# A change to a kernel

A Trainium2 kernel in Tile for eight cores. Each change is traced through the code before it is run; then its result is given, and at the end why.

## The inputs

From the reference program:

~~~python
kernel_name = 'mk_cond_seq_d2_seqx_r8_4e9589'
~~~

The reference program's inputs, by name, type and shape, before any split over the cores:

~~~text
x: bfloat16 [16, 128, 144]
cond_1152: bfloat16 [16, 144]
L0_cond_w_adaln: bfloat16 [144, 864]
L0_cond_b_adaln: bfloat16 [864]
L0_cond_w_qkv: bfloat16 [144, 432]
L0_cond_b_qkv: bfloat16 [432]
L0_cond_w_proj: bfloat16 [144, 144]
L0_cond_b_proj: bfloat16 [144]
L0_cond_w_gate: bfloat16 [144, 4]
L0_cond_w1: bfloat16 [4, 144, 576]
L0_cond_b1: bfloat16 [4, 576]
L0_cond_w2: bfloat16 [4, 576, 144]
L0_cond_b2: bfloat16 [4, 144]
L1_cond_ln1_w: bfloat16 [144]
L1_cond_ln1_b: bfloat16 [144]
L1_cond_wq: bfloat16 [144, 144]
L1_cond_wk: bfloat16 [144, 144]
L1_cond_wv: bfloat16 [144, 144]
L1_cond_wo: bfloat16 [144, 144]
L1_cond_wo_b: bfloat16 [144]
L1_cond_ln2_w: bfloat16 [144]
L1_cond_ln2_b: bfloat16 [144]
L1_cond_fc1_w: bfloat16 [144, 576]
L1_cond_fc1_b: bfloat16 [576]
L1_cond_fc2_w: bfloat16 [576, 144]
L1_cond_fc2_b: bfloat16 [144]
L1_cond_ada_w: bfloat16 [144, 864]
L1_cond_ada_b: bfloat16 [864]
~~~

## The kernel

This version passes the check below.

~~~python
import concourse.bass as bass
from concourse import mybir
from concourse.masks import make_identity
F32 = mybir.dt.float32
HF = mybir.dt.float16
BF16 = mybir.dt.bfloat16
U32 = mybir.dt.uint32
I32 = mybir.dt.int32
AF = mybir.ActivationFunctionType
OP = mybir.AluOpType
AX = mybir.AxisListType
C = 144
HC = 72
T = 128
NH = 16
HD = 9
NB = 2
def input_shard_spec():
    return {
        "x": (("core_a", "core_b", "hbm"), None, None),
        "cond_1152": (("core_a", "core_b", "hbm"), None),
    }
def ap_of(ap, dims, extra=0):
    return bass.AP(tensor=ap.tensor, offset=ap.offset + extra, ap=[list(ap.ap[0])] + [list(d) for d in dims])
def kernel(tc, ins, outs):
    nc = tc.nc
    x = ins["x"][:]
    cond = ins["cond_1152"][:]
    out = outs[0][:]
    I = {k: v[:] for k, v in ins.items()}
    with tc.sbuf_pool(name="const", bufs=1) as cp, tc.sbuf_pool(name="work", bufs=1) as wp_, tc.psum_pool(
        name="psum", bufs=1
    ) as pp:
        ctr = [0]
        BANKS = {"0": 4, "1": 2, "x": 1, "w": 1}
        def ps(tag, dtype=F32):
            tag = str(tag)
            return pp.tile([128, 512 if dtype == F32 else 1024], dtype, name=f"ps{tag}", tag=f"ps{tag}", bufs=BANKS[tag])
        def st(shape, dtype, name):
            return wp_.tile(shape, dtype, name=name, tag=name)
        phase = {"last": None, "insts": []}
        def order(inst, prev):
            tc.add_manual_dep(inst.ins, prev.ins.name,
                              mybir.DependencyInfo(mybir.DependencyClass.NoSync, mybir.DependencyReason.DATA), reason="act table order")
        def act_phase(set_name):
            p = nc.scalar.preload_act_table_set(set_name)
            for i in phase["insts"]:
                order(p, i)
            phase["insts"] = []
            phase["last"] = p
        def act_fn(o, i, f, **kw):
            r = nc.scalar.activation(o, i, f, **kw)
            order(r, phase["last"])
            phase["insts"].append(r)
            return r
        SET_EXP = "natural_log_exp_and_others"
        act_phase(SET_EXP)
        cT = cp.tile([HC, NB, 2], BF16, name="cT")
        xin = cp.tile([128, NB, C], BF16, name="xin")
        nc.sync.dma_start(out=cT[:], in_=cond.rearrange("b (k p) -> p b k", p=HC), allow_slow_non_contiguous=True)
        nc.sync.dma_start(out=xin[:], in_=x.rearrange("b t c -> t b c"))
        warm_src = cp.tile([128, 256], BF16, name="warm_src")
        nc.vector.memset(warm_src[:], 0.0)
        def warm(n):
            p = ps("w")
            for _ in range(n):
                nc.tensor.matmul(p[:, 0:256], warm_src[:, 0:128], warm_src[:], start=True, stop=True)
        def load_w(name, cols, eng, w, bias=None, wtile=None, off=0):
            t = wtile if wtile is not None else cp.tile([HC + 1, 2, cols], BF16, name=name)
            n = w.shape[-1]
            eng.dma_start(out=t[0:HC, :, off:off + n], in_=w.rearrange("(k p) n -> p k n", p=HC))
            if bias is not None:
                eng.dma_start(out=t[HC:HC + 1, 1, off:off + n], in_=bias.unsqueeze(0))
            return t
        wada = [None, None]
        wada[0] = load_w("wada0", 6 * C, nc.sync, I["L0_cond_w_adaln"], I["L0_cond_b_adaln"])
        wqkv = [None, None]
        wqkv[0] = load_w("wqkv0", 3 * C, nc.sync, I["L0_cond_w_qkv"], I["L0_cond_b_qkv"])
        sT = cp.tile([HC + 1, 2, NB], HF, name="sT")
        nc.vector.memset(sT[:], 1.0)
        th = cp.tile([HC, NB, 2], F32, name="th")
        act_fn(th[:], cT[:], AF.Exp, scale=-1.0)
        ident = cp.tile([128, 128], HF, name="ident")
        make_identity(nc, ident[:])
        ones1 = cp.tile([128, 1], F32, name="ones1")
        nc.gpsimd.memset(ones1[:], 1.0)
        epst = []
        for L, e in ((0, 1e-6), (1, 1e-5)):
            t = cp.tile([128, 1], F32, name=f"eps{L}")
            nc.gpsimd.memset(t[:], e)
            epst.append(t)
        wqkp = [cp.tile([128, 2, 2 * NH, 32], BF16, name=f"wqkp{L}") for L in range(2)]
        nc.gpsimd.memset(wqkp[0][:].bitcast(F32), 0.0)
        def pad_qk(L, engs):
            for k in range(2):
                r = HC + (k if L == 0 else 0)
                f = engs[k].copy if engs[k] is nc.scalar else engs[k].tensor_copy
                f(wqkp[L][0:r, k, :, 0:HD], wqkv[L][0:r, k, 0:2 * C].rearrange("p (h d) -> p h d", d=HD))
        nident = cp.tile([128, 128], HF, name="nident")
        sel = cp.tile([128, 128], BF16, name="sel")
        nc.gpsimd.memset(sel[:], 0.0)
        nc.gpsimd.memset(sel[0:1, :], 1.0)
        eix = cp.tile([128, 4], F32, name="eix")
        nc.gpsimd.iota(eix[:], [[1, 4]], base=0, channel_multiplier=0, allow_small_or_imprecise_dtypes=True)
        hT, oT, vaug, lg8 = [], [], [], []
        for b in range(NB):
            t = cp.tile([128, 2, T], HF, name=f"hT{b}")
            nc.gpsimd.memset(t[64:128, :, :], 0.0)
            nc.gpsimd.memset(t[64:HC + 1, 1, :], 1.0)
            hT.append(t)
            t = cp.tile([HC + 1, 2, T], HF, name=f"oT{b}")
            nc.gpsimd.memset(t[64:HC + 1, 1, :], 1.0)
            oT.append(t)
            t = cp.tile([128, NH, HD + 1], HF, name=f"vaug{b}")
            nc.gpsimd.memset(t[:, :, HD:HD + 1], 1.0)
            vaug.append(t)
            t = cp.tile([128, 8], F32, name=f"lg8{b}")
            nc.gpsimd.memset(t[:], -3.0e38)
            lg8.append(t)
        lnw = cp.tile([HC, 4, 2], BF16, name="lnw")
        for i, n in enumerate(["ln1_w", "ln1_b", "ln2_w", "ln2_b"]):
            nc.gpsimd.dma_start(out=lnw[:, i, :], in_=I["L1_cond_" + n].rearrange("(k p) -> p k", p=HC), allow_slow_non_contiguous=True)
        nc.gpsimd.memset(wqkp[1][:].bitcast(F32), 0.0)
        wada[1] = load_w("wada1", 6 * C, nc.sync, I["L1_cond_ada_w"], I["L1_cond_ada_b"])
        wo = [None, None]
        wo[0] = load_w("wo0", C, nc.sync, I["L0_cond_w_proj"], I["L0_cond_b_proj"])
        wg = cp.tile([HC, 2, 4], BF16, name="wg")
        nc.sync.dma_start(out=wg[:], in_=I["L0_cond_w_gate"].rearrange("(k p) n -> p k n", p=HC))
        w1 = cp.tile([HC + 1, 2, 4, 576], BF16, name="w1")
        for k in range(2):
            nc.sync.dma_start(out=w1[0:HC, k], in_=I["L0_cond_w1"][:, k * HC:(k + 1) * HC, :].rearrange("e p h -> p e h"))
        nc.sync.dma_start(out=w1[HC:HC + 1, 1], in_=I["L0_cond_b1"].unsqueeze(0))
        w1r = cp.tile([HC + 1, 2, 4, 64], BF16, name="w1r")
        for k in range(2):
            nc.gpsimd.tensor_copy(w1r[0:HC + k, k], w1[0:HC + k, k, :, 512:576])
        w2 = cp.tile([128, 4, 4, C], BF16, name="w2")
        nc.sync.dma_start(out=w2[:].rearrange("p e j c -> p e (j c)"),
                          in_=I["L0_cond_w2"][:, 0:512, :].rearrange("e (p j) c -> p e (j c)", j=4))
        w2s = cp.tile([128, 4, C], BF16, name="w2s")
        nc.gpsimd.memset(w2s[:].bitcast(F32), 0.0)
        for e in range(4):
            o = 64 * (e % 2)
            nc.sync.dma_start(out=w2s[o:o + 64, e, :], in_=I["L0_cond_w2"][e, 512:576, :])
        b2r = cp.tile([128, 4, C], BF16, name="b2r")
        nc.gpsimd.memset(b2r[:].bitcast(F32), 0.0)
        nc.sync.dma_start(out=b2r[0:1, :, :], in_=I["L0_cond_b2"].unsqueeze(0))
        wqkv[1] = cp.tile([HC + 1, 2, 3 * C], BF16, name="wqkv1")
        for i, n in enumerate(["wq", "wk", "wv"]):
            load_w("wqkv1", 0, nc.sync, I["L1_cond_" + n], None, wqkv[1], i * C)
        wo[1] = load_w("wo1", C, nc.sync, I["L1_cond_wo"], I["L1_cond_wo_b"])
        fc1 = cp.tile([HC + 1, 2, 640], BF16, name="fc1")
        nc.gpsimd.memset(fc1[:, :, 576:640], 0.0)
        load_w("fc1", 640, nc.sync, I["L1_cond_fc1_w"], I["L1_cond_fc1_b"], fc1, 0)
        fc2 = cp.tile([128, 5, C], BF16, name="fc2")
        nc.gpsimd.memset(fc2[64:128, 4, :], 0.0)
        nc.sync.dma_start(out=fc2[:, 0:4, :], in_=I["L1_cond_fc2_w"][0:512].rearrange("(j p) c -> p j c", p=128))
        nc.sync.dma_start(out=fc2[0:64, 4, :], in_=I["L1_cond_fc2_w"][512:576])
        fb2 = cp.tile([128, C], BF16, name="fb2")
        nc.gpsimd.memset(fb2[:], 0.0)
        nc.sync.dma_start(out=fb2[0:1, :], in_=I["L1_cond_fc2_b"].unsqueeze(0))
        G = [[None] * NB for _ in range(2)]
        wog = [[None] * NB for _ in range(2)]
        AB = [cp.tile([HC, 4, 2, NB], F32, name=f"ab{L}") for L in range(2)]
        def cond_mod(L, ns=(0, 1)):
            p = ps("x")
            ab = AB[L]
            mt = p[0:HC, 0:16].rearrange("p (v c b) -> p v c b", v=4, c=2)
            for n in ns:
                for vi, v in ((2 * n, 3 * n), (2 * n + 1, 3 * n + 1)):
                    for c in range(2):
                        col = v * C + c * HC
                        nc.tensor.matmul(mt[:, vi, c, :], wada[L][0:HC, 0, col:col + HC], sT[0:HC, 0, :], start=True, stop=False)
                        nc.tensor.matmul(mt[:, vi, c, :], wada[L][:, 1, col:col + HC], sT[:, 1, :], start=False, stop=True)
            n0, n1 = ns[0], ns[-1] + 1
            mt2 = p[0:HC, 0:16].rearrange("p (n s cb) -> p n s cb", n=2, s=2)[:, n0:n1]
            abv = ab.rearrange("p (n s) c b -> p n s (c b)", s=2)[:, n0:n1]
            if L == 0 and n0 == 0:
                nc.vector.tensor_copy(abv[:, :, 0], mt2[:, :, 0])
                nc.vector.tensor_scalar(abv[:, :, 1], mt2[:, :, 1], 1.0, None, OP.add)
            else:
                nc.scalar.copy(abv[:, :, 0], mt2[:, :, 0])
                nc.scalar.activation(abv[:, :, 1], mt2[:, :, 1], AF.Identity, bias=ones1[0:HC])
            if L == 1:
                for n in ns:
                    lw = lnw[:, 2 * n, :].unsqueeze(2).to_broadcast([HC, 2, NB])
                    lb = lnw[:, 2 * n + 1, :].unsqueeze(2).to_broadcast([HC, 2, NB])
                    tmp = cp.tile([HC, 2, NB], F32, name=f"lnt{n}")
                    nc.gpsimd.tensor_tensor(tmp[:], ab[:, 2 * n + 1], lb, OP.mult)
                    nc.gpsimd.tensor_tensor(ab[:, 2 * n], ab[:, 2 * n], tmp[:], OP.add)
                    nc.gpsimd.tensor_tensor(ab[:, 2 * n + 1], ab[:, 2 * n + 1], lw, OP.mult)
        def cond_gate(L, b, tag="x"):
            p = ps(tag)
            lh0 = sT[0:HC, 0, b:b + 1].to_broadcast([HC, 128])
            lh1 = sT[:, 1, b:b + 1].to_broadcast([HC + 1, 128])
            for gi, v in enumerate([2, 5]):
                o = p[:, gi * C:(gi + 1) * C]
                nc.tensor.matmul(o, lh0, wada[L][0:HC, 0, v * C:(v + 1) * C], start=True, stop=False)
                nc.tensor.matmul(o, lh1, wada[L][:, 1, v * C:(v + 1) * C], start=False, stop=True)
            g = cp.tile([128, 2, C], F32, name=f"G{L}{b}")
            nc.scalar.copy(g[:].rearrange("p a c -> p (a c)"), p[:, 0:2 * C])
            G[L][b] = g
            wg_ = cp.tile([HC + 1, 2, C], HF, name=f"wog{L}{b}")
            for k in range(2):
                r = HC + k
                nc.gpsimd.tensor_tensor(wg_[0:r, k], wo[L][0:r, k], g[0:r, 0, :], OP.mult)
            wog[L][b] = wg_
        lnmv = [None] * NB
        lnrs = [None] * NB
        lnxn = [None] * NB
        lnp = [None] * NB
        xcur = [xin[:, b, :] for b in range(NB)]
        def ln_stats(b):
            stats = st([128, 6], F32, f"bst{b}")
            nc.vector.bn_stats(stats[:], xcur[b])
            mv = st([128, 2], F32, f"mv{b}")
            nc.vector.bn_aggr(mv[:], stats[:])
            lnmv[b] = mv
        def ln_rs_act(L, b):
            lv = st([128, 1], F32, f"lv{b}")
            rs = st([128, 1], F32, f"rs{b}")
            act_fn(lv[:], lnmv[b][:, 1:2], AF.Ln, bias=epst[L][:])
            act_fn(rs[:], lv[:], AF.Exp, scale=-0.5)
            lnrs[b] = rs
        def run(*gens):
            gens = list(gens)
            while gens:
                for g in list(gens):
                    try:
                        next(g)
                    except StopIteration:
                        gens.remove(g)
        def ln_rs_dve(L, b):
            eps = 1e-6 if L == 0 else 1e-5
            mv = lnmv[b]
            rs = st([128, 1], F32, f"rs{b}")
            v = st([128, 1], F32, f"nv{b}")
            vh = st([128, 1], F32, f"nvh{b}")
            y0 = st([128, 1], F32, f"ny0{b}")
            y1 = st([128, 1], F32, f"ny1{b}")
            t0 = st([128, 1], F32, f"nt0{b}")
            t1 = st([128, 1], F32, f"nt1{b}")
            nc.vector.tensor_scalar(v[:], mv[:, 1:2], eps, None, OP.add)
            yield
            nc.vector.tensor_scalar(vh[:], mv[:, 1:2], eps, -0.5, OP.add, OP.mult)
            yield
            nc.vector.tensor_scalar(y0[:].bitcast(I32), v[:].bitcast(I32), -0.5, float(0x5F3759DF), OP.mult, OP.add)
            yield
            nc.vector.scalar_tensor_tensor(t0[:], y0[:], vh[:], y0[:], OP.mult, OP.mult)
            yield
            nc.vector.scalar_tensor_tensor(y1[:], t0[:], 1.5, y0[:], OP.add, OP.mult)
            yield
            nc.vector.scalar_tensor_tensor(t1[:], y1[:], vh[:], y1[:], OP.mult, OP.mult)
            yield
            nc.vector.scalar_tensor_tensor(rs[:], t1[:], 1.5, y1[:], OP.add, OP.mult)
            yield
            lnrs[b] = rs
        def x1_ln_dve(L, b):
            x1_add(L, b)
            yield
            stats = st([128, 6], F32, f"bst{b}")
            nc.vector.bn_stats(stats[:], xcur[b])
            yield
            mv = st([128, 2], F32, f"mv{b}")
            nc.vector.bn_aggr(mv[:], stats[:])
            lnmv[b] = mv
            yield
            yield from ln_rs_dve(L, b)
            ln_xn(b)
        def ln_xn(b):
            xn = st([128, C], HF, f"xn{b}")
            nc.vector.tensor_scalar(xn[:], xcur[b], lnmv[b][:, 0:1], lnrs[b][:], OP.subtract, OP.mult)
            lnxn[b] = xn
        def ln_T(b):
            p = ps(b, HF)
            for c in range(2):
                nc.tensor.transpose(p[0:HC, c * T:(c + 1) * T], lnxn[b][:, c * HC:(c + 1) * HC], ident[:])
            lnp[b] = p
        def ln_mod(L, n, b, second="dve"):
            p = lnp[b]
            A, B = AB[L][:, 2 * n + 1], AB[L][:, 2 * n]
            nc.vector.tensor_scalar(hT[b][0:HC, 0, :], p[0:HC, 0:T], A[:, 0, b:b + 1], B[:, 0, b:b + 1], OP.mult, OP.add)
            if second == "act":
                nc.scalar.activation(hT[b][0:HC, 1, :], p[0:HC, T:2 * T], AF.Identity, scale=A[:, 1, b:b + 1], bias=B[:, 1, b:b + 1])
            else:
                nc.vector.tensor_scalar(hT[b][0:HC, 1, :], p[0:HC, T:2 * T], A[:, 1, b:b + 1], B[:, 1, b:b + 1], OP.mult, OP.add)
        qT = [None] * NB
        kT = [None] * NB
        sc = [None] * NB
        mx = [None] * NB
        pe = [None] * NB
        def qk(L, b, which, eng):
            dst = st([128, 4, T], HF, f"qk{which}{b}")
            p = ps(b)
            for g in range(4):
                for k in range(2):
                    w = wqkp[L][:, k, NH * which + 4 * g:NH * which + 4 * g + 4, :].rearrange("p h d -> p (h d)")
                    nc.tensor.matmul(p[:, g * T:(g + 1) * T], w, hT[b][:, k, :], start=(k == 0), stop=(k == 1))
            d = dst[:].rearrange("p g t -> p (g t)")
            if eng == "act":
                nc.scalar.copy(d, p[:])
            else:
                nc.vector.tensor_copy(d, p[:])
            (qT if which == 0 else kT)[b] = dst
        vp = [None] * NB
        def v_evac(b):
            nc.scalar.copy(vaug[b][:, :, 0:HD], vp[b][:, 0:C].rearrange("p (h d) -> p h d", d=HD))
        def vproj(L, b, evac=True, tag=None):
            r1 = HC + 1 if L == 0 else HC
            p = ps(b if tag is None else tag)
            for k in range(2):
                r = HC if k == 0 else r1
                nc.tensor.matmul(p[:, 0:C], hT[b][0:r, k, :], wqkv[L][0:r, k, 2 * C:3 * C], start=(k == 0), stop=(k == 1))
            vp[b] = p
            if evac:
                v_evac(b)
        def s_alloc(b):
            sc[b] = [None] * 4
            mx[b] = st([128, 4, 4], HF, f"mx{b}")
            pe[b] = st([128, 4, 4 * T], HF, f"P{b}")
        def s_mm(b, rs, tag=None):
            for r in rs:
                sc[b][r] = ps(b if r < 2 else 0)
            for g in range(4):
                for r in rs:
                    nc.tensor.matmul(sc[b][r][:, g * T:(g + 1) * T], qT[b][32 * r:32 * r + 32, g, :], kT[b][32 * r:32 * r + 32, g, :],
                                     start=True, stop=True)
        def s_max(b, r):
            nc.vector.tensor_reduce(mx[b][:, r, :], sc[b][r][:].rearrange("p (g k) -> p g k", k=T), AX.X, OP.max)
        def st_mm(b, rs):
            for g in range(4):
                for r in rs:
                    nc.tensor.matmul(sc[b][r][:, g * T:(g + 1) * T], kT[b][32 * r:32 * r + 32, g, :], qT[b][32 * r:32 * r + 32, g, :],
                                     start=(g == 0), stop=False, skip_group_check=True)
            for r in rs:
                for g in range(4):
                    nc.tensor.matmul(sc[b][r][:, g * T:(g + 1) * T], mx[b][:, r, g:g + 1].to_broadcast([128, 128]), nident[:],
                                     start=False, stop=True, skip_group_check=True)
        def s_exp(b, r):
            act_fn(pe[b][:, r, :], sc[b][r][:], AF.Exp, scale=1.0 / 3.0)
        pvp = [None] * NB
        ot = [None] * NB
        t2 = [None] * NB
        prj = [None] * NB
        def pv(b):
            p = ps(b)
            for r in range(4):
                for g in range(4):
                    h = 4 * g + r
                    nc.tensor.matmul(p[:, h * 10:(h + 1) * 10], pe[b][:, r, g * T:(g + 1) * T], vaug[b][:, h, :], start=True, stop=True)
            pvp[b] = p
        def o_norm(b):
            v = pvp[b][:, 0:160].rearrange("p (h d) -> p h d", d=10)
            rc = st([128, NH, 1], F32, f"rc{b}")
            nc.vector.reciprocal(rc[:], v[:, :, HD:HD + 1])
            o = st([128, NH, HD], HF, f"o{b}")
            nc.vector.tensor_tensor(o[:], v[:, :, 0:HD], rc[:].to_broadcast([128, NH, HD]), OP.mult)
            ot[b] = o
        def o_T(b):
            of = ot[b][:].rearrange("p h d -> p (h d)")
            p2 = ps(b, HF)
            for c in range(2):
                nc.tensor.transpose(p2[0:HC, c * T:(c + 1) * T], of[:, c * HC:(c + 1) * HC], ident[:])
            t2[b] = p2
        def o_evac(b):
            nc.scalar.copy(oT[b][0:HC].rearrange("p c t -> p (c t)"), t2[b][0:HC, 0:2 * T])
        def proj(L, b):
            p3 = ps(b)
            for k in range(2):
                r = HC + k
                nc.tensor.matmul(p3[:, 0:C], oT[b][0:r, k, :], wog[L][b][0:r, k, :], start=(k == 0), stop=(k == 1))
            prj[b] = p3
        def x1_add(L, b):
            x1 = st([128, C], F32, f"x1_{L}{b}")
            nc.vector.tensor_tensor(x1[:], xcur[b], prj[b][:, 0:C], OP.add)
            xcur[b] = x1[:]
        rp = [None] * NB
        cw = [None] * NB
        acc = [None] * NB
        hm = [None] * NB
        def router_mm(b):
            p = ps("x")
            for k in range(2):
                nc.tensor.matmul(p[:, 0:4], hT[b][0:HC, k, :], wg[:, k, :], start=(k == 0), stop=(k == 1))
            rp[b] = p
        def router(b):
            nc.vector.tensor_copy(lg8[b][:, 0:4], rp[b][:, 0:4])
            yield
            top = st([128, 8], F32, f"top{b}")
            idx = st([128, 8], U32, f"idx{b}")
            nc.vector.max_with_indices(top[:], idx[:], lg8[b][:])
            yield
            d = st([128, 1], F32, f"d{b}")
            nc.vector.tensor_tensor(d[:], top[:, 0:1], top[:, 1:2], OP.subtract)
            yield
            th_ = st([128, 1], F32, f"thd{b}")
            act_fn(th_[:], d[:], AF.Tanh, scale=0.5)
            yield
            idf = st([128, 2], F32, f"idf{b}")
            nc.vector.tensor_copy(idf[:], idx[:, 0:2])
            yield
            g1 = st([128, 1], F32, f"g1{b}")
            g2 = st([128, 1], F32, f"g2{b}")
            nc.vector.tensor_scalar(g1[:], th_[:], 0.5, 0.5, OP.mult, OP.add)
            yield
            nc.vector.tensor_scalar(g2[:], th_[:], -0.5, 0.5, OP.mult, OP.add)
            yield
            c1 = st([128, 4], F32, f"c1{b}")
            c2 = st([128, 4], F32, f"c2{b}")
            c = st([128, 4], F32, f"cw{b}")
            nc.vector.tensor_scalar(c1[:], eix[:], idf[:, 0:1], g1[:], OP.is_equal, OP.mult)
            yield
            nc.vector.tensor_scalar(c2[:], eix[:], idf[:, 1:2], g2[:], OP.is_equal, OP.mult)
            yield
            nc.vector.tensor_tensor(c[:], c1[:], c2[:], OP.add)
            cw[b] = c
            yield
        def m1(b, e, tag=None):
            if hm[b] is None:
                hm[b] = st([128, 18, T], BF16, f"hm{b}")
            n = 4 if e < 4 else 2
            p = ps(b if tag is None else tag)
            for i in range(n):
                for k in range(2):
                    r = HC + k
                    if e < 4:
                        w = w1[0:r, k, e, 0:512].rearrange("p (m j) -> p j m", j=4)[:, i, :]
                    else:
                        w = w1r[0:r, k, 2 * i:2 * i + 2, :].rearrange("p e m -> p (e m)")
                    nc.tensor.matmul(p[:, i * T:(i + 1) * T], w, hT[b][0:r, k, :], start=(k == 0), stop=(k == 1))
            act_fn(hm[b][:, 4 * e:4 * e + n, :].rearrange("p j t -> p (j t)"), p[:, 0:n * T], AF.Gelu_apprx_tanh)
        accs = [[None] * 4 for _ in range(NB)]
        def m2(b, e, tag):
            p = ps(tag)
            accs[b][e] = p
            nc.tensor.matmul(p[:, 0:C], sel[:], b2r[:, e, :], start=True, stop=False)
            for j in range(4):
                nc.tensor.matmul(p[:, 0:C], hm[b][:, 4 * e + j, :], w2[:, e, j, :], start=False, stop=False)
            nc.tensor.matmul(p[:, 0:C], hm[b][:, 16 + e // 2, :], w2s[:, e, :], start=False, stop=True)
        def comb(b, e):
            src = accs[b][e][:, 0:C]
            a_ = st([128, C], F32, f"acc{b}{e}")
            if e == 0:
                nc.vector.tensor_scalar(a_[:], src, cw[b][:, e:e + 1], None, OP.mult)
            else:
                nc.vector.scalar_tensor_tensor(a_[:], src, cw[b][:, e:e + 1], acc[b][:], OP.mult, OP.add)
            acc[b] = a_
        def x2_add(b):
            t = st([128, C], F32, f"mg{b}")
            nc.vector.tensor_tensor(t[:], acc[b][:], G[0][b][:, 1, :], OP.mult)
            yield
            x2 = st([128, C], F32, f"x2{b}")
            nc.vector.tensor_tensor(x2[:], t[:], xcur[b], OP.add)
            xcur[b] = x2[:]
            yield
        fc2g = [None] * NB
        fb2g = [None] * NB
        def fold_fc2(b):
            f = cp.tile([128, 5, C], BF16, name=f"fc2g{b}")
            nc.gpsimd.tensor_tensor(f[:], fc2[:], G[1][b][:, 1, :].unsqueeze(1).to_broadcast([128, 5, C]), OP.mult)
            fb = cp.tile([128, C], BF16, name=f"fb2g{b}")
            nc.gpsimd.tensor_tensor(fb[:], fb2[:], G[1][b][:, 1, :], OP.mult)
            fc2g[b], fb2g[b] = f, fb
        hl = [None] * NB
        f1p = {}
        def f1_act(b, i):
            j, n = ((0, 4), (4, 1))[i]
            act_fn(hl[b][:, j:j + n, :].rearrange("p j t -> p (j t)"), f1p[b, i][:, 0:n * T], AF.Gelu)
        def f1(b, i, act=True):
            if i == 0:
                hl[b] = st([128, 5, T], BF16, f"hl{b}")
            j, n = ((0, 4), (4, 1))[i]
            p = f1p[b, i] = ps(b)
            for c in range(n):
                for k in range(2):
                    r = HC + k
                    nc.tensor.matmul(p[:, c * T:(c + 1) * T], fc1[0:r, k, (j + c) * 128:(j + c + 1) * 128], hT[b][0:r, k, :],
                                     start=(k == 0), stop=(k == 1))
            if act:
                f1_act(b, i)
        yout = cp.tile([128, NB, C], BF16, name="yout")
        def f2(b):
            p = ps(b)
            nc.tensor.matmul(p[:, 0:C], sel[:], fb2g[b][:], start=True, stop=False)
            for j in range(5):
                nc.tensor.matmul(p[:, 0:C], hl[b][:, j, :], fc2g[b][:, j, :], start=False, stop=(j == 4))
            nc.vector.tensor_tensor(yout[:, b, :], xcur[b], p[:, 0:C], OP.add)
        def attn_tail(L):
            a, c = 0, 1
            if L == 0:
                s_mm(c, [0, 1])
                cond_gate(1, 0)
                st_mm(a, [0, 1])
            else:
                vproj(L, c, False, "x")
                st_mm(a, [0, 1])
                s_mm(c, [0, 1])
                v_evac(c)
            s_max(c, 0)
            s_max(c, 1)
            s_exp(a, 0)
            s_exp(a, 1)
            cond_gate(L, 1)
            st_mm(a, [2, 3])
            s_exp(a, 2)
            s_exp(a, 3)
            s_mm(c, [2, 3])
            s_max(c, 2)
            s_max(c, 3)
            st_mm(c, [0, 1])
            s_exp(c, 0)
            warm(1)
            pv(a)
            s_exp(c, 1)
            o_norm(a)
            st_mm(c, [2, 3])
            s_exp(c, 2)
            o_T(a)
            o_evac(a)
            s_exp(c, 3)
            cond_mod(L, (1,))
            proj(L, a)
            x1_add(L, a)
            warm(2)
            pv(c)
            ln_stats(a)
            ln_rs_act(L, a)
            if L == 0:
                cond_mod(1, (0,))
            warm(4)
            o_norm(c)
            ln_xn(a)
            o_T(c)
            o_evac(c)
            ln_T(a)
            ln_mod(L, 1, a)
            proj(L, c)
            x1_add(L, c)
            ln_stats(c)
            ln_rs_act(L, c)
            act_phase(SET_G[L])
            ln_xn(c)
        SET_G = {0: "gelu_apprx_tanh_and_others", 1: "gelu_and_others"}
        with tc.manual_schedule(engines={mybir.EngineType.PE, mybir.EngineType.Activation, mybir.EngineType.DVE}):
            warm(14)
            nc.vector.tensor_scalar(th[:], th[:], 1.0, None, OP.add)
            nc.vector.reciprocal(th[:], th[:])
            nc.vector.tensor_tensor(sT[0:HC].rearrange("p k b -> p b k"), th[:], cT[:], OP.mult)
            ln_stats(0)
            ln_stats(1)
            ln_rs_act(0, 0)
            ln_rs_act(0, 1)
            ln_xn(0)
            cond_mod(0, (0,))
            ln_xn(1)
            pad_qk(0, [nc.scalar, nc.scalar])
            warm(3)
            ln_T(0)
            ln_mod(0, 0, 0)
            warm(1)
            ln_T(1)
            ln_mod(0, 0, 1)
            nc.vector.tensor_scalar(nident[:], ident[:], -1.0, None, OP.mult)
            warm(1)
            qk(0, 0, 0, "act")
            qk(0, 0, 1, "dve")
            vproj(0, 0)
            qk(0, 1, 0, "act")
            qk(0, 1, 1, "act")
            s_alloc(0)
            s_alloc(1)
            s_mm(0, range(4))
            for r in range(4):
                s_max(0, r)
            vproj(0, 1)
            cond_gate(0, 0)
            attn_tail(0)
            pad_qk(1, [nc.gpsimd, nc.gpsimd])
            m1(0, 0)
            router_mm(0)
            m1(0, 4)
            m1(0, 1)
            rt = router(0)
            for _ in range(3):
                next(rt)
            m1(0, 2)
            ln_T(1)
            next(rt)
            ln_mod(0, 1, 1)
            for _ in rt:
                pass
            m1(0, 3, 1)
            m2(0, 0, 0)
            m1(1, 0)
            m2(0, 1, 0)
            comb(0, 0)
            comb(0, 1)
            router_mm(1)
            m2(0, 2, 0)
            comb(0, 2)
            m1(1, 4)
            m2(0, 3, 0)
            comb(0, 3)
            rt = router(1)
            m1(1, 1, 0)
            def lnchain():
                yield from x2_add(0)
                ln_stats(0)
                yield
                yield from ln_rs_dve(1, 0)
                ln_xn(0)
            m1(1, 2, 0)
            for _ in range(4):
                next(rt)
            m1(1, 3)
            act_phase(SET_EXP)
            m2(1, 0, "x")
            m2(1, 1, "w")
            def rest():
                yield from rt
                comb(1, 0)
                yield
                comb(1, 1)
                yield
            run(lnchain(), rest())
            m2(1, 2, "x")
            m2(1, 3, "w")
            ln_T(0)
            ln_mod(1, 0, 0)
            comb(1, 2)
            comb(1, 3)
            qk(1, 0, 0, "act")
            for _ in x2_add(1):
                pass
            ln_stats(1)
            qk(1, 0, 1, "act")
            vproj(1, 0)
            ln_rs_act(1, 1)
            ln_xn(1)
            s_alloc(0)
            s_alloc(1)
            warm(2)
            s_mm(0, range(4))
            s_max(0, 0)
            warm(2)
            ln_T(1)
            ln_mod(1, 0, 1)
            warm(5)
            s_max(0, 1)
            s_max(0, 2)
            s_max(0, 3)
            qk(1, 1, 0, "act")
            qk(1, 1, 1, "act")
            attn_tail(1)
            fold_fc2(0)
            fold_fc2(1)
            every = [cp.tile([64, 8, 2 * C], BF16, name=f"every{b}") for b in range(NB)]
            with tc.collective(replica_groups=[list(range(8))], shared_outs=[e[:] for e in every], sems=2) as cc:
                f1(0, 0, False)
                f1(0, 1, False)
                warm(2)
                ln_T(1)
                ln_mod(1, 1, 1, "dve")
                f1_act(0, 0)
                f1_act(0, 1)
                warm(3)
                f1(1, 0)
                f1(1, 1)
                f2(0)
                inc = cc.remote_dma_broadcast_einops(every[0][:], yout[:, 0, :], remote_sem=cc.sems[0], repeat="R (q t) f -> S q R (t f)", sizes={"t": 2})
                f2(1)
                cc.remote_dma_broadcast_einops(every[1][:], yout[:, 1, :], remote_sem=cc.sems[1], repeat="R (q t) f -> S q R (t f)", sizes={"t": 2})
                for b in range(NB):
                    cc.wait_inc(cc.sems[b], inc, acquire=[every[b][:]])
                    nc.sync.dma_start(out=out.rearrange("(r b) (q t) c -> b q r (t c)", b=NB, t=2)[b], in_=every[b][:])
~~~

## The check

Each version is built for the chip and then run in the instruction-level simulator with its race detector on. The run must end, and the outputs must be finite and agree with the reference within bounds. A version can fail by a data race, a semaphore race, a deadlock, NaN or inf, wrong values, a read of memory that it has not written, or a refusal by the build. The simulator fills memory that was never written with NaN and refuses most reads of bytes that still belong to an earlier tile. Tile gives a tile its slot at its first write; tiles of one tag take their slots in the order in which the code first writes them, while other ready work may be reordered; a deadlock over slots is found when the kernel is built. The race detector takes semaphore waits and drains, with what follows from them, as order. Queue order serves between TensorE's matmuls and transposes, except in the row-tile case below; on another engine it does not order a compute instruction's write after an earlier compute instruction's read, whatever the distance. It also counts as data races, when nothing orders them, two engines on one PSUM bank and 32-partition quadrant, reads included; two matmuls from different row tiles of one tiling mode into one bank and quadrant; and two Pool instructions in which different Q7 cores both read or both write the same 16 partitions, the cores being counted from each operand's start partition. A wait on an engine's compute instruction covers its earlier compute instructions. Most reads of SBUF or PSUM bytes last written under another tensor's name are refused, padding included.

## Change 1, to the kernel above

~~~diff
--- before.py
+++ after.py
@@ -131,19 +131,17 @@
             nc.sync.dma_start(out=w1[0:HC, k], in_=I["L0_cond_w1"][:, k * HC:(k + 1) * HC, :].rearrange("e p h -> p e h"))
         nc.sync.dma_start(out=w1[HC:HC + 1, 1], in_=I["L0_cond_b1"].unsqueeze(0))
         w1r = cp.tile([HC + 1, 2, 4, 64], BF16, name="w1r")
-        for k in range(2):
-            nc.gpsimd.tensor_copy(w1r[0:HC + k, k], w1[0:HC + k, k, :, 512:576])
-        w2 = cp.tile([128, 4, 4, C], BF16, name="w2")
-        nc.sync.dma_start(out=w2[:].rearrange("p e j c -> p e (j c)"),
+        w2 = cp.tile([128, 4, 6, C], BF16, name="w2")
+        nc.gpsimd.memset(w2[:, :, 4:6, :].bitcast(F32), 0.0)
+        nc.sync.dma_start(out=w2[:, :, 0:4, :].rearrange("p e j c -> p e (j c)"),
                           in_=I["L0_cond_w2"][:, 0:512, :].rearrange("e (p j) c -> p e (j c)", j=4))
-        w2s = cp.tile([128, 4, C], BF16, name="w2s")
-        nc.gpsimd.memset(w2s[:].bitcast(F32), 0.0)
         for e in range(4):
             o = 64 * (e % 2)
-            nc.sync.dma_start(out=w2s[o:o + 64, e, :], in_=I["L0_cond_w2"][e, 512:576, :])
-        b2r = cp.tile([128, 4, C], BF16, name="b2r")
-        nc.gpsimd.memset(b2r[:].bitcast(F32), 0.0)
-        nc.sync.dma_start(out=b2r[0:1, :, :], in_=I["L0_cond_b2"].unsqueeze(0))
+            nc.sync.dma_start(out=w2[o:o + 64, e, 4, :], in_=I["L0_cond_w2"][e, 512:576, :])
+        nc.sync.dma_start(out=w2[0:1, :, 5, :], in_=I["L0_cond_b2"].unsqueeze(0))
+        def w1r_copy():
+            for k in range(2):
+                nc.gpsimd.tensor_copy(w1r[0:HC + k, k], w1[0:HC + k, k, :, 512:576])
         wqkv[1] = cp.tile([HC + 1, 2, 3 * C], BF16, name="wqkv1")
         for i, n in enumerate(["wq", "wk", "wv"]):
             load_w("wqkv1", 0, nc.sync, I["L1_cond_" + n], None, wqkv[1], i * C)
@@ -221,6 +219,10 @@
             act_fn(lv[:], lnmv[b][:, 1:2], AF.Ln, bias=epst[L][:])
             act_fn(rs[:], lv[:], AF.Exp, scale=-0.5)
             lnrs[b] = rs
+        def ln_rs(L, b):
+            rs = st([128, 1], F32, f"rs{b}")
+            nc.gpsimd.tensor_scalar(rs[:], lnmv[b][:, 1:2], 1e-6 if L == 0 else 1e-5, -0.5, OP.add, OP.pow)
+            lnrs[b] = rs
         def run(*gens):
             gens = list(gens)
             while gens:
@@ -229,43 +231,6 @@
                         next(g)
                     except StopIteration:
                         gens.remove(g)
-        def ln_rs_dve(L, b):
-            eps = 1e-6 if L == 0 else 1e-5
-            mv = lnmv[b]
-            rs = st([128, 1], F32, f"rs{b}")
-            v = st([128, 1], F32, f"nv{b}")
-            vh = st([128, 1], F32, f"nvh{b}")
-            y0 = st([128, 1], F32, f"ny0{b}")
-            y1 = st([128, 1], F32, f"ny1{b}")
-            t0 = st([128, 1], F32, f"nt0{b}")
-            t1 = st([128, 1], F32, f"nt1{b}")
-            nc.vector.tensor_scalar(v[:], mv[:, 1:2], eps, None, OP.add)
-            yield
-            nc.vector.tensor_scalar(vh[:], mv[:, 1:2], eps, -0.5, OP.add, OP.mult)
-            yield
-            nc.vector.tensor_scalar(y0[:].bitcast(I32), v[:].bitcast(I32), -0.5, float(0x5F3759DF), OP.mult, OP.add)
-            yield
-            nc.vector.scalar_tensor_tensor(t0[:], y0[:], vh[:], y0[:], OP.mult, OP.mult)
-            yield
-            nc.vector.scalar_tensor_tensor(y1[:], t0[:], 1.5, y0[:], OP.add, OP.mult)
-            yield
-            nc.vector.scalar_tensor_tensor(t1[:], y1[:], vh[:], y1[:], OP.mult, OP.mult)
-            yield
-            nc.vector.scalar_tensor_tensor(rs[:], t1[:], 1.5, y1[:], OP.add, OP.mult)
-            yield
-            lnrs[b] = rs
-        def x1_ln_dve(L, b):
-            x1_add(L, b)
-            yield
-            stats = st([128, 6], F32, f"bst{b}")
-            nc.vector.bn_stats(stats[:], xcur[b])
-            yield
-            mv = st([128, 2], F32, f"mv{b}")
-            nc.vector.bn_aggr(mv[:], stats[:])
-            lnmv[b] = mv
-            yield
-            yield from ln_rs_dve(L, b)
-            ln_xn(b)
         def ln_xn(b):
             xn = st([128, C], HF, f"xn{b}")
             nc.vector.tensor_scalar(xn[:], xcur[b], lnmv[b][:, 0:1], lnrs[b][:], OP.subtract, OP.mult)
@@ -432,26 +397,32 @@
         def m2(b, e, tag):
             p = ps(tag)
             accs[b][e] = p
-            nc.tensor.matmul(p[:, 0:C], sel[:], b2r[:, e, :], start=True, stop=False)
+            w = w2g[b][:] if e == 3 else w2[:, e]
+            nc.tensor.matmul(p[:, 0:C], sel[:], w[:, 5, :], start=True, stop=False)
+            nc.tensor.matmul(p[:, 0:C], hm[b][:, 16 + e // 2, :], w[:, 4, :], start=False, stop=False)
             for j in range(4):
-                nc.tensor.matmul(p[:, 0:C], hm[b][:, 4 * e + j, :], w2[:, e, j, :], start=False, stop=False)
-            nc.tensor.matmul(p[:, 0:C], hm[b][:, 16 + e // 2, :], w2s[:, e, :], start=False, stop=True)
+                nc.tensor.matmul(p[:, 0:C], hm[b][:, 4 * e + j, :], w[:, j, :], start=False, stop=(j == 3))
+        w2g = [None] * NB
+        def fold_w2(b):
+            w2g[b] = cp.tile([128, 6, C], BF16, name=f"w2g{b}")
+            nc.gpsimd.tensor_tensor(w2g[b][:], w2[:, 3], G[0][b][:, 1, :].unsqueeze(1).to_broadcast([128, 6, C]), OP.mult)
         def comb(b, e):
             src = accs[b][e][:, 0:C]
             a_ = st([128, C], F32, f"acc{b}{e}")
+            sc_ = cw[b][:, e:e + 1]
             if e == 0:
-                nc.vector.tensor_scalar(a_[:], src, cw[b][:, e:e + 1], None, OP.mult)
+                nc.vector.tensor_scalar(a_[:], src, sc_, None, OP.mult)
             else:
-                nc.vector.scalar_tensor_tensor(a_[:], src, cw[b][:, e:e + 1], acc[b][:], OP.mult, OP.add)
+                nc.vector.scalar_tensor_tensor(a_[:], src, sc_, acc[b][:], OP.mult, OP.add)
             acc[b] = a_
-        def x2_add(b):
-            t = st([128, C], F32, f"mg{b}")
-            nc.vector.tensor_tensor(t[:], acc[b][:], G[0][b][:, 1, :], OP.mult)
-            yield
-            x2 = st([128, C], F32, f"x2{b}")
-            nc.vector.tensor_tensor(x2[:], t[:], xcur[b], OP.add)
-            xcur[b] = x2[:]
-            yield
+            if e == 2:
+                t = st([128, C], F32, f"mg{b}")
+                nc.vector.tensor_tensor(t[:], a_[:], G[0][b][:, 1, :], OP.mult)
+                u = st([128, C], F32, f"mx1{b}")
+                nc.vector.tensor_tensor(u[:], t[:], xcur[b], OP.add)
+                acc[b] = u
+            if e == 3:
+                xcur[b] = a_[:]
         fc2g = [None] * NB
         fb2g = [None] * NB
         def fold_fc2(b):
@@ -490,6 +461,7 @@
                 s_mm(c, [0, 1])
                 cond_gate(1, 0)
                 st_mm(a, [0, 1])
+                w1r_copy()
             else:
                 vproj(L, c, False, "x")
                 st_mm(a, [0, 1])
@@ -500,6 +472,12 @@
             s_exp(a, 0)
             s_exp(a, 1)
             cond_gate(L, 1)
+            if L == 0:
+                fold_w2(0)
+                pad_qk(1, [nc.gpsimd, nc.gpsimd])
+                fold_w2(1)
+            else:
+                fold_fc2(1)
             st_mm(a, [2, 3])
             s_exp(a, 2)
             s_exp(a, 3)
@@ -517,30 +495,31 @@
             o_T(a)
             o_evac(a)
             s_exp(c, 3)
+            act_phase(SET_G[L])
             cond_mod(L, (1,))
             proj(L, a)
             x1_add(L, a)
             warm(2)
             pv(c)
             ln_stats(a)
-            ln_rs_act(L, a)
+            ln_rs(L, a)
+            o_norm(c)
+            ln_xn(a)
             if L == 0:
                 cond_mod(1, (0,))
             warm(4)
-            o_norm(c)
-            ln_xn(a)
             o_T(c)
             o_evac(c)
+            warm(1)
             ln_T(a)
             ln_mod(L, 1, a)
+            warm(2)
             proj(L, c)
             x1_add(L, c)
             ln_stats(c)
-            ln_rs_act(L, c)
-            act_phase(SET_G[L])
-            ln_xn(c)
+            ln_rs(L, c)
         SET_G = {0: "gelu_apprx_tanh_and_others", 1: "gelu_and_others"}
-        with tc.manual_schedule(engines={mybir.EngineType.PE, mybir.EngineType.Activation, mybir.EngineType.DVE}):
+        with tc.manual_schedule(engines={mybir.EngineType.PE, mybir.EngineType.Activation, mybir.EngineType.DVE, mybir.EngineType.Pool}):
             warm(14)
             nc.vector.tensor_scalar(th[:], th[:], 1.0, None, OP.add)
             nc.vector.reciprocal(th[:], th[:])
@@ -574,98 +553,89 @@
             vproj(0, 1)
             cond_gate(0, 0)
             attn_tail(0)
-            pad_qk(1, [nc.gpsimd, nc.gpsimd])
             m1(0, 0)
             router_mm(0)
             m1(0, 4)
-            m1(0, 1)
             rt = router(0)
             for _ in range(3):
                 next(rt)
+            m1(0, 1)
+            next(rt)
+            ln_xn(1)
             m1(0, 2)
             ln_T(1)
-            next(rt)
+            for _ in range(3):
+                next(rt)
             ln_mod(0, 1, 1)
             for _ in rt:
                 pass
             m1(0, 3, 1)
+            fold_fc2(0)
             m2(0, 0, 0)
-            m1(1, 0)
+            router_mm(1)
+            comb(0, 0)
             m2(0, 1, 0)
-            comb(0, 0)
             comb(0, 1)
-            router_mm(1)
+            rt = router(1)
+            next(rt)
+            next(rt)
             m2(0, 2, 0)
             comb(0, 2)
-            m1(1, 4)
             m2(0, 3, 0)
             comb(0, 3)
-            rt = router(1)
-            m1(1, 1, 0)
-            def lnchain():
-                yield from x2_add(0)
-                ln_stats(0)
-                yield
-                yield from ln_rs_dve(1, 0)
-                ln_xn(0)
+            ln_stats(0)
+            ln_rs(1, 0)
+            next(rt)
+            next(rt)
+            m1(1, 0)
+            m1(1, 4, 0)
+            ln_xn(0)
+            m1(1, 1)
+            for _ in rt:
+                pass
             m1(1, 2, 0)
-            for _ in range(4):
-                next(rt)
-            m1(1, 3)
-            act_phase(SET_EXP)
-            m2(1, 0, "x")
-            m2(1, 1, "w")
-            def rest():
-                yield from rt
-                comb(1, 0)
-                yield
-                comb(1, 1)
-                yield
-            run(lnchain(), rest())
-            m2(1, 2, "x")
-            m2(1, 3, "w")
             ln_T(0)
             ln_mod(1, 0, 0)
-            comb(1, 2)
-            comb(1, 3)
+            m1(1, 3)
             qk(1, 0, 0, "act")
-            for _ in x2_add(1):
-                pass
-            ln_stats(1)
-            qk(1, 0, 1, "act")
+            qk(1, 0, 1, "dve")
             vproj(1, 0)
-            ln_rs_act(1, 1)
-            ln_xn(1)
+            act_phase(SET_EXP)
             s_alloc(0)
             s_alloc(1)
-            warm(2)
+            m2(1, 0, "x")
+            comb(1, 0)
+            m2(1, 1, "w")
+            comb(1, 1)
             s_mm(0, range(4))
             s_max(0, 0)
+            m2(1, 2, "x")
+            comb(1, 2)
+            m2(1, 3, "w")
+            comb(1, 3)
+            ln_stats(1)
+            ln_rs(1, 1)
+            s_max(0, 1)
+            ln_xn(1)
             warm(2)
             ln_T(1)
             ln_mod(1, 0, 1)
-            warm(5)
-            s_max(0, 1)
             s_max(0, 2)
             s_max(0, 3)
             qk(1, 1, 0, "act")
             qk(1, 1, 1, "act")
             attn_tail(1)
-            fold_fc2(0)
-            fold_fc2(1)
             every = [cp.tile([64, 8, 2 * C], BF16, name=f"every{b}") for b in range(NB)]
             with tc.collective(replica_groups=[list(range(8))], shared_outs=[e[:] for e in every], sems=2) as cc:
-                f1(0, 0, False)
-                f1(0, 1, False)
+                f1(0, 0)
+                f1(0, 1)
+                ln_xn(1)
                 warm(2)
                 ln_T(1)
                 ln_mod(1, 1, 1, "dve")
-                f1_act(0, 0)
-                f1_act(0, 1)
-                warm(3)
+                f2(0)
                 f1(1, 0)
                 f1(1, 1)
-                f2(0)
                 inc = cc.remote_dma_broadcast_einops(every[0][:], yout[:, 0, :], remote_sem=cc.sems[0], repeat="R (q t) f -> S q R (t f)", sizes={"t": 2})
                 f2(1)
                 cc.remote_dma_broadcast_einops(every[1][:], yout[:, 1, :], remote_sem=cc.sems[1], repeat="R (q t) f -> S q R (t f)", sizes={"t": 2})
~~~

### Trace

1. Hunks in order.
   - `w2` grows to `[128, 4, 6, C]` and absorbs `w2s` (index 4) and `b2r` (index 5). One Pool memset covers 4:6, and the DMAs now land in `w2`. The `w1r` copy becomes `w1r_copy()`.
   - `ln_rs` is new: a Pool `tensor_scalar` with add then pow. `ln_rs_dve` and `x1_ln_dve` go.
   - `m2` reads `w2[:, e]`, or `w2g[b]` for e = 3. `fold_w2` is new. `comb` absorbs `x2_add`.
   - `attn_tail` calls `w1r_copy`, `fold_w2`, `pad_qk(1)` or `fold_fc2(1)`, moves `act_phase(SET_G[L])` up, uses `ln_rs`, and drops the last `ln_xn(c)`.
   - Pool joins `manual_schedule`.
   - The main sequence and the collective body are reordered.

2. Are all bytes of `w2` written before they are read? Per e a row has 6*144 = 864 elements. Indices 0..3 come from the main DMA on 128 partitions. Indices 4 and 5 are zeroed for all four e by `w2[:, :, 4:6, :].bitcast(F32)`. Its offset is 576 elements = 1152 bytes and its innermost run is 144 bf16 = 72 fp32, so the view divides evenly. Next, `w2[o:o + 64, e, 4, :]` fills rows 0..63 for e = 0, 2 and rows 64..127 for e = 1, 3; `w2[0:1, :, 5, :]` fills row 0. The DMAs overlap the memset under one tensor name, so Tile orders them. No NaN bytes remain.

3. Does `m2` still compute the same sum? `sel` has ones in row 0 only, so `w[:, 5, :]` adds the bias. `hm[b][:, 16 + e // 2, :]` holds two experts' 64 rows stacked by "p e m", and the zero half of index 4 removes the other expert. The group opens with `start=True` on the bias and ends at j == 3. For e = 0, 1, 2 only the order of addition differs.

4. Is the fold algebra right? After e = 2, `u = (c0*y0 + c1*y1 + c2*y2)*G + x1` and `acc[b] = u`. At e = 3, `scalar_tensor_tensor(src * cw + acc)` gives c3*(y3*G) + u, because `w2g` is `w2[:, 3] * G` for all six indices, bias included. That equals the old x2. `xcur[b]` still names x1 at e = 2 and becomes `a_` only at e = 3. The extra bf16 rounding of `w2g` is of the size that `fc2g` already carries. Each DVE instruction has at most one PSUM input, `src`. The values match.

5. Are the folds fed in time? `fold_w2(0)` needs `G[0][0]`, made by `cond_gate(0, 0)` before `attn_tail(0)`. `fold_w2(1)` follows `cond_gate(L, 1)` with L = 0. `fold_fc2(0)` in the main sequence needs `G[1][0]`, made in `attn_tail(0)` by `cond_gate(1, 0)`; `fold_fc2(1)` in the tail with L = 1 follows `cond_gate(1, 1)`. `w1r_copy` precedes `m1(0, 4)`, and `pad_qk(1)` precedes `qk(1, 0, 0)`. No Python `None` is indexed.

6. Is `ln_rs` legal and correct? Its operands are `[128, 1]` fp32 in SBUF with immediates, so GpSimd's ban on PSUM is not touched. (var + eps)^-0.5 is the same quantity as exp(-0.5 ln). Whether Pool's `tensor_scalar` takes pow, the Trainium skill does not say; that stays a residual risk.

7. Can Pool's cores conflict? The Trainium skill's GPSIMD page states that consecutive Pool instructions are no barrier between Q7 cores. Every new Pool operand (`w2`, `w2g`, `G`, `rs`, `mv`) starts at partition 0, so core k meets only its own 16 partitions. The start-64 memsets are on `hT`, `oT` and `fc2`. Of these only `fc2` is read by Pool later, a read after a write, for which Tile tracks the dependency; the moved folds keep that edge.

8. Do the single-slot work tags block? `rs1` goes `ln_rs_act(0, 1)`, read by the first `ln_xn(1)`; `ln_rs(0, 1)` in the tail, read by `ln_xn(1)` after the fourth `next(rt)`; `ln_rs(1, 1)`, read by the `ln_xn(1)` after `s_max(0, 1)`; then the tail again, read inside the collective. Each new write stands after the previous reader. `mv1` and `xn1` follow the same pattern, and `rs0` is read by `ln_xn(a)` or `ln_xn(0)` before its next write.

9. Do the PSUM tags block? Tag 0 has 4, tag 1 has 2, x and w one each.
   - In the tail, `sc[0]` holds four of tag 0 until its exps; `s_mm(c, [2, 3])` then takes two, and `pv(a)` a third. For c, tag 1 holds two until `s_exp(c, 0)` and `s_exp(c, 1)`, before `pv(c)`.
   - Middle: `router_mm(0)` holds x until the first `next(rt)`; `router_mm(1)` comes later and is read by the next `next(rt)`. `m2(0, e, 0)` is followed by its `comb` each time.
   - Before `s_mm(0, range(4))`, the tag 0 tiles of `m1(1, 2, 0)`, `ln_T(0)`, both `qk(1, 0, ...)` and `vproj(1, 0)` all have their last reader earlier in the text. `m2(1, 0, "x")` and `m2(1, 2, "x")` are separated by `comb(1, 0)`; the w pair by `comb(1, 1)`, and `warm(2)` follows `comb(1, 3)`.
   - End: `f1(0, 0)`, `f1(0, 1)` and `f2(0)` use tag 0; `ln_T(1)`, two `f1(1, i)` and `f2(1)` use tag 1, each after an earlier read.
   
   Every wait points backward in the written order, so four fixed engine orders cannot close a cycle.

10. Are the router generators consumed correctly? Ten yields: copy, max, d, tanh, idf, g1, g2, c1, c2, c. For b = 0 the calls are 3 + 1 + 3 + rest, so `cw[0]` exists before `comb(0, 0)`. For b = 1 they are 2 + 2 + rest, finished before `comb(1, 0)`.

11. Is an activation run under the wrong table? The Trainium skill's ScalarE page warns that a missing function gives smooth wrong values with no fault. `act_phase(SET_G[L])` now follows `s_exp(c, 3)`, the tail's last Exp; the Ln/Exp pair there is gone. What follows before `m1` is copy and Identity, and the page lists copy and identity as filler in every set. Tanh for b = 1 is the fourth `next(rt)`, before `act_phase(SET_EXP)`, as are all `m1(1, *)`. The final Gelus follow the second `SET_G`.

12. Is `hT` overwritten early? `ln_mod(1, 0, 0)` follows every `m1(0, *)` and `router_mm(0)`. `ln_mod(1, 0, 1)` follows `m1(1, 3)` and `router_mm(1)`. In the collective, `f1(0, *)` reads `hT[0]` written in the tail, and `ln_mod(1, 1, 1, "dve")` precedes `f1(1, 0)`.

13. Does Pool's manual order harm the collective? All compute on Pool stands before the `with tc.collective` line, and `yout[:, 0, :]` is written by `f2(0)` before the first broadcast. How the collective's own Pool instructions enter a manual order is not printed; nothing shown makes one wait on later work.

14. Space: `w2` adds 2304 bytes, matching the removed `w2s` and `b2r`; `w2g` adds 3456 and `mx1` replaces `x2`. Growth is small.

15. Weighing: no certain fault was found. The riskiest new access is `fold_w2` reading the merged `w2[:, 3]`, closed by the memset of 4:6 plus the three DMA lines. Residual risks are pow on Pool and the manual Pool order around the collective. The forecast is a pass.

Verdict before the run: it passes the check (chance of passing: 80 in 100).

### Result

The version was refused by the build.

~~~text
AssertionError: tensor_scalar on nc.gpsimd: op0=add and op1=pow must each be one of bypass, add, subtract, mult, max, min, is_equal, is_gt, is_ge, is_le, is_lt, the Pool engine's TENSOR_SCALAR op set (neuron-cc: NCC_IXCG966 "Instruction engine check failed (Pool)"; a bit-vector op pair is a Vector-engine-only form there, NCC_IBIR766). not_equal and the bit-vector ops run on nc.vector.tensor_scalar; divide, pow, mod and abs_max on neither engine's tensor_scalar
~~~

## Trying a fix

The message names `op0=add` and `op1=pow` of a `tensor_scalar` on `nc.gpsimd`. The only such line is the one in the new `ln_rs`, first reached at `ln_rs(L, a)` in `attn_tail(0)`. Pool's set holds add but not pow, and the message excludes pow from both engines, so changing the engine alone would not help. Step 6 left this as an open risk. All five printed calls share that helper. The repair should supply (var + eps)^-0.5 without an activation, because `act_phase(SET_G[L])` now precedes the tail's calls and Ln/Exp there would need the other table. The removed `ln_rs_dve` did it on DVE with add, mult and two Newton steps, a sequence that the passing kernel ran; putting it inside `ln_rs` mends every call.

~~~diff
--- before.py
+++ after.py
@@ -222,5 +222,19 @@
         def ln_rs(L, b):
             rs = st([128, 1], F32, f"rs{b}")
-            nc.gpsimd.tensor_scalar(rs[:], lnmv[b][:, 1:2], 1e-6 if L == 0 else 1e-5, -0.5, OP.add, OP.pow)
+            eps = 1e-6 if L == 0 else 1e-5
+            mv = lnmv[b]
+            v = st([128, 1], F32, f"nv{b}")
+            vh = st([128, 1], F32, f"nvh{b}")
+            y0 = st([128, 1], F32, f"ny0{b}")
+            y1 = st([128, 1], F32, f"ny1{b}")
+            t0 = st([128, 1], F32, f"nt0{b}")
+            t1 = st([128, 1], F32, f"nt1{b}")
+            nc.vector.tensor_scalar(v[:], mv[:, 1:2], eps, None, OP.add)
+            nc.vector.tensor_scalar(vh[:], mv[:, 1:2], eps, -0.5, OP.add, OP.mult)
+            nc.vector.tensor_scalar(y0[:].bitcast(I32), v[:].bitcast(I32), -0.5, float(0x5F3759DF), OP.mult, OP.add)
+            nc.vector.scalar_tensor_tensor(t0[:], y0[:], vh[:], y0[:], OP.mult, OP.mult)
+            nc.vector.scalar_tensor_tensor(y1[:], t0[:], 1.5, y0[:], OP.add, OP.mult)
+            nc.vector.scalar_tensor_tensor(t1[:], y1[:], vh[:], y1[:], OP.mult, OP.mult)
+            nc.vector.scalar_tensor_tensor(rs[:], t1[:], 1.5, y1[:], OP.add, OP.mult)
             lnrs[b] = rs
         def run(*gens):
~~~

No pow remains, and the seven DVE instructions are the ones the passing kernel used for layer 1, block 0. Six small scratch tiles per block return, as before the change. Each call rewrites them after their last reader in DVE order, so no slot cycle forms. Two Newton steps now also serve the other four calls, a small rounding risk. The build stopped early, so the reordered middle, the folds and Pool's manual order around the collective may still hide a fault. Chance of passing: 84 in 100.

The patched version passed the check.

The pass confirms that removing pow from `ln_rs` cures the refusal and that the reordered program holds; the patched version was not run on a chip. It gives up one part of the change: the inverse square root runs on DVE and not on Pool. "All five printed calls" is false: four are printed, and with both tails run they make six runs in all, five besides the `ln_rs(1, 0)` of the main sequence, not "the other four calls". "Six small scratch tiles per block return, as before the change" is also wrong for block 1: before the change only block 0 had them, since `ln_rs_dve` was run for block 0 alone.

## Why change 1 failed

The builder holds each op of a Pool `tensor_scalar` to a fixed set of arithmetic and comparison ops, and one op outside the set stops the whole build. The rule comes from the message. Before the change no line used pow: the value came from Ln and Exp activations, or from the multiply-and-add chain on DVE.

The trace in hindsight. Step 6 stopped short. It headed itself "Is `ln_rs` legal and correct?", checked shapes, memory and arithmetic, and then left pow on Pool as "a residual risk". Step 15 forecast a pass with that question open and named `fold_w2` the riskiest new access, which the passing run of the patched version clears. The printed code gave a warning: none of the kernel's other `tensor_scalar` calls uses pow, and the removed `ln_rs_dve` built the inverse square root from multiplies, adds and a bit trick. That is a sign, not a proof; someone who knows the Pool op set would have decided it from the one line.

Step 7 says "Every new Pool operand" starts at partition 0, which holds. The Pool copies of `pad_qk` and `w1r_copy`, which were only moved, are not on its list; they too start at partition 0.

Step 8's `rs1` order and step 10's count of ten yields stand on recount. Step 14's 3456 bytes for `w2g` is right as the sum of two tiles, each 6*144*2 = 1728 bytes.

To carry over. When a change moves arithmetic to another engine or fuses two ops into one `tensor_scalar`, check each op against the set which that instruction accepts on that engine. An operator that appears nowhere else in the passing kernel deserves a doubt that weighs in the forecast.
